# A change to a kernel

A Trainium2 kernel in raw Bass. Each change is traced through the code before it is run; then its result is given, and at the end why.

## The inputs

The reference program's inputs, by name, type and shape:

~~~text
x: float32 [8192, 128]
adj: float32 [8192, 8192]
L0_gnn_gcn_w: float32 [128, 128]
L0_gnn_gcn_b: float32 [128]
L0_gnn_ln_g: float32 [128]
L0_gnn_ln_b: float32 [128]
L0_gnn_w_in: float32 [128, 512]
L0_gnn_conv_w: float32 [256, 4]
L0_gnn_conv_b: float32 [256]
L0_gnn_w_xp: float32 [256, 40]
L0_gnn_w_dt: float32 [8, 256]
L0_gnn_b_dt: float32 [256]
L0_gnn_A_log: float32 [256, 16]
L0_gnn_D_skip: float32 [256]
L0_gnn_w_out: float32 [256, 128]
L0_ffn_W_ih: float32 [512, 128]
L0_ffn_W_hh: float32 [512, 128]
L0_ffn_b_ih: float32 [512]
L0_ffn_b_hh: float32 [512]
L0_ffn_W_lin: float32 [2, 128]
L0_ffn_b_lin: float32 [2]
L0_ffn_fw_att: float32 [1, 128]
L0_ffn_bw_att: float32 [1, 128]
~~~

## The kernel

This version passes the check below. Parts that the changes do not touch are left out, as marked.

~~~python
from contextlib import ExitStack
import numpy as np
import concourse.bass as bass
from concourse import mybir
N = 8192
D = 128
P = 128
CH = 512
NC = N // CH
BLK = N // P
PB = 4
PIECES = BLK // PB
# ... lines 13 to 15 left out
DIRECT = NC - 3
DI = 256
HV = DI // P
DS = 16
TAPS = 4
HALO = TAPS - 1
DR = 8
BC = 2 * DS
XPW = 3 * BC + DR
# ... lines 25 to 28 left out
HS = NSEG // 2
# ... lines 30 to 34 left out
WSIZE = dict(gcn=D, w_in=2 * DI, w_xp=HV * XPW, w_dt=DI, w_out=HV * D, w_ih=4 * D, w_hh=4 * D)
# ... lines 36 to 40 left out
VSIZE = dict(gcn_b=1, ln_g=1, ln_b=1, conv_b=HV, conv_w=HV * TAPS, b_dt=HV, d_skip=HV, fw=1, bw=1,
             a_log=HV * DS, w_lin=2, b_lin=2, go_ih=2, go_hh=2)
VOFF, _o = {}, 0
for _n, _s in VSIZE.items():
# ... lines 45 to 54 stand in the diff
    if isinstance(k, int):
        before = PRE_STEPS * (min(k, NC + 1) - 1) + POST_STEPS * max(0, k - 3)
    else:
        before = (PRE_STEPS + POST_STEPS) * k - (PRE_STEPS + 3 * POST_STEPS)
    names = [s[0] for s in SHARED if (pre and s[2] == "pre") or (post and s[2] == "post")]
    return before + names.index(step)
# ... lines 61 to 73 stand in the diff
    x1_dram = nc.dram_tensor("x1_scratch", (NC, P, CH), F32, kind="Internal").ap()
    xl_dram = nc.dram_tensor("xl_scratch", (NC, P, CH), F32, kind="Internal").ap()
    ctx = ExitStack()
    with ctx:
        def sb(name, shape, dt=F32):
            return ctx.enter_context(nc.sbuf_tensor(name, shape, dt))
        def sem(name):
            return ctx.enter_context(nc.semaphore(name))
        xh = sb("xh", [P, (SEG + 1) * NSEG])
        xn = xh[:, 0:N].rearrange("p (b d) -> p b d", d=D)
        hs = xh[:, :].rearrange("p (t s) -> p t s", s=NSEG)
        ring = sb("ring", [P, RING * PB * CH])
        xls = ring[:, :].rearrange("p (c t) -> p c t", c=NC)
        w_sb = sb("w_sb", [P, WTOT])
# ... lines 88 to 93 stand in the diff
        negbw = sb("negbw", [P, 1])
        go_bias = sb("go_bias", [P, 2])
        bc_parts = [sb(f"bc_parts{i}", [PARTS * BC, CH], BF) for i in range(2)]
        bc_mid = sb("bc_mid", [PARTS * BC, CH], BF)
        hstate = sb("hstate", [P, DS * HV])
        bias_in = sb("bias_in", [PARTS * BC, 2 * P])
# ... lines 100 to 106 stand in the diff
            a = at[0]
            at[0] += n
            assert at[0] <= WORK, at[0]
            return work[:, a:a + n]
        def halves(ap):
            return ap.rearrange("p (h t) -> p h t", h=HV)
        W2 = HV * CH
        dbu = [halves(carve(W2)) for _ in range(2)]
        hb = [halves(carve(W2)) for _ in range(2)]
        hc = [halves(carve(W2)) for _ in range(2)]
        xc = [halves(carve(HV * (HALO + CH + 1))) for _ in range(2)]
        u = [halves(carve(W2)) for _ in range(2)]
        sz = [halves(carve(W2)) for _ in range(2)]
        dt = [halves(carve(W2)) for _ in range(2)]
        dtu = [halves(carve(W2)) for _ in range(2)]
        acc = halves(carve(W2))
        yv = halves(carve(W2))
        pre_only = at[0]
        wa, wb, wc, wd = (halves(carve(W2)) for _ in range(4))
        m1, ht, sq, rs = (carve(CH) for _ in range(4))
        dbc, r1 = carve(CH), carve(CH)
# ... lines 128 to 133 stand in the diff
        x1_all = carve(N)
        inc = [carve(1 + CH) for _ in range(2)]
        wsel = [carve(CH) for _ in range(2)]
        h2 = [carve(CH) for _ in range(2)]
        inc_bw = [carve(CH) for _ in range(2)]
        at[0] = pre_only
        c_in = carve(NSEG)
        tg_c = carve(2 * NSEG)
        tg_c_half = tg_c.rearrange("p (k b s) -> p b k s", k=2, b=2)
        c_st = tg_c[:, NSEG:2 * NSEG]
        sg = [carve(3 * HS) for _ in range(2)]
        ig_fc = [carve(2 * HS) for _ in range(2)]
        tc = [carve(HS) for _ in range(2)]
        diff = carve(2 * (NSEG - 1))
# ... lines 148 to 159 left out
        def V(name, i=0):
            return v_sb[:, VOFF[name] + i:VOFF[name] + i + 1]
        bank = [ctx.enter_context(nc.psum_tensor(f"bank{i}", [P, CH], F32)) for i in range(8)]
        mixed, shared = bank[0], bank[2]
        da = [bank[1][:, :], bank[7][:, :]]
        da_drain = [[xh[:, (4 + HV * i + h) * CH:(5 + HV * i + h) * CH] for h in range(HV)] for i in range(2)]
        y_bank = [bank[0], bank[7]]
        ident = xh[:, CH:CH + P]
        c_sb = [xh[:, (2 + i) * CH:(3 + i) * CH] for i in range(2)]
        b_bank = [bank[3], bank[4]]
        c_bank = [bank[5], bank[6]]
# ... lines 171 to 173 left out
        def sems(names):
            return [sem(n) for n in names.split()]
        consts_in, bias_loaded = sems("consts_in bias_loaded")
        consts_ready, sel_ready, init_done, bias_ready = sems("consts_ready sel_ready init_done bias_ready")
        x_in = [sem(f"x_in{i}") for i in range(XG)]
        adj_in = [sem(f"adj_in{i}") for i in range(RING)]
        xt_in = [sem(f"xt_in{i}") for i in range(2)]
        row_sum, row_mean, row_centred, row_sq = sems("row_sum row_mean row_centred row_sq")
# ... lines 182 to 188 stand in the diff
        rem_dt, sum_dt, dt_ready, dtu_ready = sems("rem_dt sum_dt dt_ready dtu_ready")
        b_ready, c_ready, da_ready, dbu_done = sems("b_ready c_ready da_ready dbu_done")
        scan_done, state_saved, hc_done, y_added = sems("scan_done state_saved hc_done y_added")
        c_copied, y_summed, ident_ready = sems("c_copied y_summed ident_ready")
        skip_ready, y_skip, y_ready = sems("skip_ready y_skip y_ready")
        x1_stored, psq_ready, prstd_ready = sems("x1_stored psq_ready prstd_ready")
        xl_ready, xl_stored, xls_in = sems("xl_ready xl_stored xls_in")
        lstm_init, guess_ready, gates_ready = sems("lstm_init guess_ready gates_ready")
        sg_ready, ig_fc_ready = sems("sg_ready ig_fc_ready")
        cell_ready, tc_ready, hid_ready = sems("cell_ready tc_ready hid_ready")
        agree_ready, agree_sum, flag_ready = sems("agree_ready agree_sum flag_ready")
        flag_seen, check_step = sems("flag_seen check_step")
        logit_ready, wsel_ready, inc_set, inc_ready = sems("logit_ready wsel_ready inc_set inc_ready")
        carry_ready, h2_ready, fwd_done, inc_bw_ready = sems("carry_ready h2_ready fwd_done inc_bw_ready")
        bwd_done, total_ready, x1_in, out_ready, out_done = sems("bwd_done total_ready x1_in out_ready out_done")
        block = ctx.enter_context(nc.Block())
        def iterations(eng, step):
# ... lines 206 to 209 left out
            with eng.Fori(4, NC - 1, 2) as k:
# ... lines 211 to 213 left out
                step(k, k % 2, *flags(k))
        def by_chunk(eng, step):
            for c in range(2):
                step(c, c)
# ... lines 218 to 223 stand in the diff
                dest = xls[:, k - 3, :]
                eng.wait_ge(adj_used, PIECES * NC)
            else:
                dest = xlc
                wait(eng, xl_stored, 16 * (k - 3))
            ops.tensor_tensor(out=dest.rearrange("p (t s) -> p s t", s=SPC), in0=xd.rearrange("p (s t) -> p s t", s=SPC),
                              in1=prs.rearrange("p (s t) -> p s t", s=SPC), op=ALU.mult).then_inc(xl_ready, 1)
        @block.sync
        def _(sp):
            def load_x(g):
                cols = slice(g * GB * D, (g + 1) * GB * D)
                sp.dma_start(xh[:, cols], x_rows[:, cols]).then_inc(x_in[g], 16)
            for g in range(2):
                load_x(g)
            def step(k, par, adj, pre, scan, post):
# ... lines 239 to 247 stand in the diff
                        if isinstance(k, int) and k == 0:
                            if j + 2 < XG:
                                load_x(j + 2)
                            if j == PIECES - 1:
                                sp.dma_start(w_sb[:, :], weights).then_inc(consts_in, 16)
                                sp.dma_start(v_sb[:, :], vectors).then_inc(consts_in, 16)
            iterations(sp, step)
            sp.wait_ge(adj_used, PIECES * NC)
            sp.wait_ge(xl_stored, 16 * DIRECT)
            sp.dma_start(xls[:, 0:DIRECT, :], xl_dram[0:DIRECT].rearrange("c p t -> p c t")).then_inc(xls_in, 16)
            sp.wait_ge(x1_stored, 16 * NC)
            sp.wait_ge(xl_ready, NC)
            sp.dma_start(x1_all.rearrange("p (c t) -> p c t", c=NC), x1_dram.rearrange("c p t -> p c t")).then_inc(x1_in, 16)
            for i in range(NC):
                sp.wait_ge(out_ready, i + 1)
                sp.dma_start(out_t[i], fin_all[:, i * CH:(i + 1) * CH]).then_inc(out_done, 16)
            sp.wait_ge(out_done, 16 * NC)
        @block.tensor
        def _(pe):
            def step(k, par, adj, pre, scan, post):
                if isinstance(k, int) and k == 1:
# ... lines 269 to 274 stand in the diff
                    wait(pe, shared_read, i)
                    out = shared[:, :]
# ... lines 277 to 284 stand in the diff
                    elif name in ("xc0", "xc1", "z0", "z1"):
                        b = ("xc0", "xc1", "z0", "z1").index(name)
                        pe.wait_ge(h_ready, k)
                        ins = [(W("w_in", b * P, (b + 1) * P), ht)]
                    elif name == "dbc":
                        pe.wait_ge(u_ready, k)
                        out = shared[0:XPW, :]
                        ins = [(W("w_xp", h * XPW, (h + 1) * XPW), u[1 - par][:, h, :]) for h in range(HV)]
                    elif name in ("dt0", "dt1"):
                        h = int(name[2])
                        o = WOFF["w_dt"] + h * P
                        ins = [(w_sb[0:XPW, o:o + P], dbc[0:XPW, :])]
# ... lines 297 to 321 stand in the diff
                        spread_c(s)
                def state_sum(n, c):
                    if n == 0:
# ... lines 325 to 331 stand in the diff
                    last.then_inc(y_summed, 1)
                def shared_steps(s, part):
                    for name, slot, stage in SHARED:
                        now = planned(k, s, stage)
                        if now is not None and slot == now + part and (pre if stage == "pre" else post):
                            shared_step(name)
                for s in range(16):
# ... lines 339 to 347 stand in the diff
                    if adj:
                        if s == 0:
                            wait(pe, mixed_copied, k)
                        r = s % RING
                        if not scan:
                            if isinstance(k, int) and k == 0 and s * PB % GB == 0:
                                pe.wait_ge(xn_ready, s * PB // GB + 1)
                        pe.wait_ge(adj_in[r], 16 * (PIECES // RING) * k + 16 * (s // RING + 1))
                        for b in range(PB):
# ... lines 357 to 360 left out
                            last = nc.tensor.matmul(mixed[:, :], xn[:, j, :], a, start=(j == 0), stop=(j == BLK - 1))
                        last.then_inc(adj_used, 1)
# ... lines 363 to 376 left out
            def input_part(t, tau_par, b, alone=False):
                g = gates[b][tau_par]
                nc.tensor.matmul(g[:, 0:BG * HS], bias_w[:, :], bias_cols, start=True, stop=False, skip_group_check=True)
                for q in range(4):
                    last = nc.tensor.matmul(g[:, q * HS:(q + 1) * HS], W("w_ih", q * D, (q + 1) * D),
# ... lines 382 to 385 left out
            def hidden_part(t, tau_par, b, done):
                g = gates[b][tau_par]
                wait(pe, hid_ready, done)
                for q in range(4):
                    last = nc.tensor.matmul(g[:, q * HS:(q + 1) * HS], W("w_hh", q * D, (q + 1) * D),
# ... lines 391 to 427 left out
        def _(act):
# ... lines 429 to 433 left out
            for g in range(XG):
# ... lines 435 to 438 left out
                nc.scalar.activation(sq_rows, xn[:, blk, :], ACT.Square).then_inc(row_sq, 1)
                act.wait_ge(row_var, g + 1)
                nc.scalar.activation(stat[:, 2, blk], stat[:, 1, blk], ACT.Ln,
                                     bias=eps[:, :], scale=1.0 / D).then_inc(row_ln, 1)
                act.wait_ge(row_ln, g + 1)
                nc.scalar.activation(stat[:, 3, blk], stat[:, 2, blk], ACT.Exp,
                                     scale=-0.5).then_inc(row_rstd, 1)
            act.wait_ge(consts_in, 32)
            o = VOFF["a_log"]
            nc.scalar.activation(a_neg[:, :], v_sb[:, o:o + HV * DS], ACT.Exp).then_inc(init_done, 1)
            def step(k, par, adj, pre, scan, post):
                cs, q = k - 2, 1 - par
                def written(name):
                    act.wait_ge(shared_written, shared_index(name, k, pre, post) + 1)
                def pre_part(s):
                    if s == 0:
# ... lines 455 to 485 stand in the diff
                        act.wait_ge(shared_read, shared_index("z1", k, pre, post) + 1)
                        nc.scalar.activation(sz[q], sz[q], ACT.Silu).then_inc(sz_ready, 1)
                        act.preload_act_table_set(LN_EXP)
                    if s == 9:
                        written("dbc")
                        nc.scalar.activation(dbc[0:XPW, :], shared[0:XPW, :], ACT.Copy).then_inc(shared_read, 1)
                        act.wait_ge(shared_read, shared_index("dbc", k, pre, post) + 1)
                        nc.scalar.activation(bc_parts[q][:, :], dbc[0:PARTS * BC, :], ACT.Copy).then_inc(high_ready, 1)
                    if s == 10:
                        for h in range(HV):
                            written(f"dt{h}")
                            nc.scalar.activation(wa[:, h, :], shared[:, :], ACT.Relu, bias=V("b_dt", h)).then_inc(pos_dt, 1)
                            nc.scalar.activation(wb[:, h, :], shared[:, :], ACT.Abs, bias=V("b_dt", h)).then_inc(shared_read, 1)
                    if s == 11:
                        act.wait_ge(shared_read, shared_index("dt1", k, pre, post) + 1)
                        nc.scalar.activation(wb, wb, ACT.Exp, scale=-1.0).then_inc(exp_dt, 1)
                        act.wait_ge(exp_dt, k)
                        nc.scalar.activation(wc, wb, ACT.Identity, bias=1.0).then_inc(one_dt, 1)
                        act.wait_ge(one_dt, k)
                        nc.scalar.activation(wd, wc, ACT.Ln).then_inc(log_dt, 1)
                    if s == 12:
                        act.wait_ge(r1_ready, k)
                        nc.scalar.activation(bc_mid[:, :], r1[0:PARTS * BC, :], ACT.Copy).then_inc(mid_rounded, 1)
                        act.wait_ge(mid_rounded, k)
                        nc.scalar.activation(bc_parts[q][BC:2 * BC, :], bc_mid[BC:2 * BC, :], ACT.Copy).then_inc(mid_ready, 1)
                def post_part(s):
                    if s == 0:
# ... lines 513 to 540 stand in the diff
                        nc.scalar.activation(m1, mixed[:, :], ACT.Copy).then_inc(mixed_copied, 1)
                    if scan:
                        if s == 0:
                            act.wait_ge(dt_ready, cs + 1)
                        for h in range(HV):
                            if drains(k):
                                act.wait_ge(scan_done, HV * DS * cs + (HV * (s - 2) + h + 1))
                            else:
# ... lines 549 to 554 stand in the diff
                        post_part(planned(k, s, "post"))
                if scan and drains(k):
                    copy_c(DS - 1)
            iterations(act, step)
# ... lines 559 to 565 left out
            def run_steps(begin, base):
                with act.Fori(begin, SEG - 1, 2) as t:
                    for e in range(2):
                        for b in range(2):
# ... lines 570 to 574 left out
                            nc.scalar.activation(sg[b][:, 2 * HS:3 * HS], g[:, 3 * HS:4 * HS], ACT.Sigmoid,
                                                 bias=go_bias[:, 1:2])
# ... lines 577 to 586 left out
            def scaled_sum(i, q):
                act.wait_ge(inc_ready, i + 1)
                wait(act, bwd_done, i - 1)
                nc.scalar.activation(inc_bw[q], inc[q][:, 1:CH + 1], ACT.Copy, scale=negbw[:, :]).then_inc(inc_bw_ready, 1)
            def chunk(i, q):
                wait(act, fwd_done, i - 1)
                nc.scalar.activation(h2[q].rearrange("p (s t) -> p t s", s=SPC),
                                     hs[:, 1:SEG + 1, bass.ds(i * SPC, SPC)], ACT.Copy, scale=2.0).then_inc(h2_ready, 1)
                if not (isinstance(i, int) and i == 0):
# ... lines 596 to 600 left out
        def _(pool):
            nc.gpsimd.memset(sel[:, :], 0.0).then_inc(sel_ready, 1)
            view = sel[:, :].rearrange("p (n m) -> p n m", m=P)
            for g in range(PARTS):
# ... lines 605 to 613 stand in the diff
                    if s == 12:
                        pool.wait_ge(log_dt, k)
                        pool.wait_ge(rem_dt, k)
                        nc.gpsimd.tensor_tensor(out=wb, in0=wd, in1=wb, op=ALU.subtract).then_inc(sum_dt, 1)
                    if s == 13:
                        pool.wait_ge(sum_dt, k)
                        pool.wait_ge(pos_dt, HV * k)
                        nc.gpsimd.tensor_tensor(out=dt[q], in0=wa, in1=wb, op=ALU.add).then_inc(dt_ready, 1)
                    if s == 14:
                        pool.wait_ge(dt_ready, k)
                        nc.gpsimd.tensor_tensor(out=dtu[q], in0=dt[q], in1=u[q], op=ALU.mult).then_inc(dtu_ready, 1)
                def post_part(s):
                    if s == 0 and not drains(k):
                        pool.wait_ge(y_added, (DS - 1) * (k - 2))
                        pool.wait_ge(skip_ready, k - 2)
                        nc.gpsimd.tensor_tensor(out=yv, in0=yv, in1=acc, op=ALU.add).then_inc(y_skip, 1)
# ... lines 630 to 652 stand in the diff
                    pool.wait_ge(ident_ready, 1)
                    nc.gpsimd.affine_select(out=ident, in_=ident, compare_op=ALU.not_equal, fill=1.0, base=0,
                                            pattern=[[-1, P]], channel_multiplier=1).then_inc(ident_ready, 1)
# ... lines 656 to 661 stand in the diff
                        add(s - 1)
                    if pre:
                        pre_part(s)
                    if post and s > 0:
                        post_part(planned(k, s, "post"))
                if scan and not drains(k):
                    add(DS - 1)
            iterations(pool, step)
            def chunk(i, q):
# ... lines 671 to 673 left out
                nc.gpsimd.tensor_tensor(out=o, in0=inc_bw[q], in1=o, op=ALU.add).then_inc(bwd_done, 1)
            by_chunk(pool, chunk)
        @block.vector
        def _(dve):
# ... lines 678 to 684 left out
            def spread(k, g):
                return stat[:, k, blocks(g)].unsqueeze(2).broadcast_to([P, GB, D])
# ... lines 687 to 718 left out
            for i in range(PARTS):
# ... lines 720 to 722 left out
                for _ in range(i):
                    link(nc.vector.tensor_tensor(out=full[r], in0=full[r], in1=bias_mid[r, :], op=ALU.subtract))
# ... lines 725 to 729 left out
            def step(k, par, adj, pre, scan, post):
                cs, q = k - 2, 1 - par
                def written(name):
                    dve.wait_ge(shared_written, shared_index(name, k, pre, post) + 1)
                def side_part(slot):
                    s, t = planned(k, slot, "pre"), planned(k, slot, "post")
                    if drains(k):
                        if post and slot == (1 if k == NC else 2):
# ... lines 738 to 768 stand in the diff
                                                op=ALU.subtract).then_inc(r1_ready, 1)
                    if pre and s == 12 and not drains(k):
                        dve.wait_ge(one_dt, k)
                        nc.vector.scalar_tensor_tensor(out=wb, in0=wc, scalar=-1.0, in1=wb, op0=ALU.add,
                                                       op1=ALU.subtract).then_inc(rem_dt, 1)
                    if pre and s == 13:
                        dve.wait_ge(mid_rounded, k)
                        nc.vector.tensor_tensor(out=bc_parts[q][2 * BC:3 * BC, :], in0=r1[2 * BC:3 * BC, :],
                                                in1=bc_mid[2 * BC:3 * BC, :], op=ALU.subtract).then_inc(low_ready, 1)
                def finish_y():
                    dve.wait_ge(skip_ready, k - 2)
                    if k == NC:
                        dve.wait_ge(y_added, (DS - 1) * (NC - 2))
                        nc.vector.tensor_tensor(out=yv, in0=yv, in1=acc, op=ALU.add).then_inc(y_skip, 1)
                    else:
                        dve.wait_ge(y_summed, DS * (k - NC))
                        for h in range(HV):
                            last = nc.vector.tensor_tensor(out=yv[:, h, :], in0=yv[:, h, :], in1=y_bank[h][:, :], op=ALU.add)
# ... lines 787 to 790 left out
                def make_dt(s):
# ... lines 792 to 797 left out
                    if s == 13:
                        dve.wait_ge(sum_dt, k)
                        dve.wait_ge(pos_dt, HV * k)
                        nc.vector.tensor_tensor(out=dt[q], in0=wa, in1=wb, op=ALU.add).then_inc(dt_ready, 1)
                    if s == 14:
                        dve.wait_ge(dt_ready, k)
                        nc.vector.tensor_tensor(out=dtu[q], in0=dt[q], in1=u[q], op=ALU.mult).then_inc(dtu_ready, 1)
                def both(ap):
                    return ap[:, :].unsqueeze(1).broadcast_to([P, HV, CH])
                def make_dbu(n):
                    dve.wait_ge(b_ready, DS * cs + n + 1)
                    wait(dve, scan_done, HV * (DS * cs + n - 1) if isinstance(cs, int) else HV * DS * cs + HV * (n - 1))
                    nc.vector.tensor_tensor(out=dbu[n % 2], in0=dtu[par], in1=both(b_bank[n % 2]),
                                            op=ALU.mult).then_inc(dbu_done, 1)
                def make_hc(n):
                    dve.wait_ge(c_ready, DS * cs + n + 1)
                    dve.wait_ge(scan_done, HV * DS * cs + HV * (n + 1))
# ... lines 815 to 828 stand in the diff
                    dve.wait_ge(dtu_ready, NC)
                    nc.vector.memset(hs[:, 0, :], 0.0)
                    if WARM < SEG:
                        nc.vector.memset(hs[:, SEG - WARM, :], 0.0)
                    nc.vector.memset(c_in, 0.0)
                    nc.vector.memset(passes, 0.0)
                    nc.vector.tensor_tensor(out=tie, in0=V("b_lin", 0), in1=V("b_lin", 1), op=ALU.subtract)
                    nc.vector.memset(c_st, 0.0).then_inc(lstm_init, 1)
                    dve.wait_ge(lstm_init, 1)
                    nc.vector.tensor_tensor(out=wlin, in0=V("w_lin", 1).broadcast_to([P, P]),
                                            in1=V("w_lin", 0).broadcast_to([P, P]), op=ALU.subtract).then_inc(lstm_init, 1)
                if isinstance(k, int) and k == NC + 2:
                    lstm_setup()
                for s in range(16):
                    side_part(s)
                    if not scan:
                        continue
                    if s == 0:
                        dve.wait_ge(dtu_ready, cs + 1)
                        make_dbu(0)
                    if s < DS - 1:
                        make_dbu(s + 1)
                    for h in range(HV):
                        dve.wait_ge(da_ready, HV * DS * cs + (HV * s + h + 1))
# ... lines 853 to 859 stand in the diff
                    if s >= 1:
                        after_scan(s - 1)
                if scan:
                    after_scan(DS - 1)
                if isinstance(k, int) and k == NC + 2:
# ... lines 865 to 871 left out
            def run_steps(begin, base):
# ... lines 873 to 893 left out
            with dve.While(lambda: dve.snap(go_on)):
                pn = dve.snap(pass_no)
                run_steps(0, 2 * SEG * pn + 2 * WARM)
                base = checks * pn + links_before
# ... lines 898 to 1002 left out
~~~

## The check

Each version is built for the chip and then run in the instruction-level simulator with its race detector on. The run must end, and the outputs must be finite and agree with the reference within bounds. A version can fail by a data race, a semaphore race, a deadlock, NaN or inf, wrong values, a read of memory that it has not written, or a refusal by the build. The simulator fills memory that was never written with NaN and refuses most reads of bytes that still belong to an earlier tile. The race detector takes semaphore waits and drains, with what follows from them, as order. Queue order serves between TensorE's matmuls and transposes, except in the row-tile case below; on another engine it does not order a compute instruction's write after an earlier compute instruction's read, whatever the distance. It also counts as data races, when nothing orders them, two engines on one PSUM bank and 32-partition quadrant, reads included; two matmuls from different row tiles of one tiling mode into one bank and quadrant; and two Pool instructions in which different Q7 cores both read or both write the same 16 partitions, the cores being counted from each operand's start partition. A wait on an engine's compute instruction covers its earlier compute instructions. Most reads of SBUF or PSUM bytes last written under another tensor's name are refused, padding included.

## Change 1, to the kernel above

~~~diff
--- before.py
+++ after.py
@@ -45,10 +45,10 @@
     VOFF[_n] = _o
     _o += _s
 VTOT = _o
-SHARED = [("gcn", 0, "pre"), ("mean", 1, "pre"), ("var", 2, "pre"), ("out", 3, "post"),
-          ("pmean", 4, "post"), ("xc0", 5, "pre"), ("xc1", 5.5, "pre"), ("z0", 6, "pre"),
-          ("z1", 6.5, "pre"), ("pvar", 7, "post"), ("dbc", 9, "pre"), ("dt0", 10, "pre"),
-          ("dt1", 10.5, "pre")]
+SHARED = [("gcn", 0, "pre"), ("cen", 1, "pre"), ("var", 2, "pre"), ("xc0", 4, "pre"), ("xc1", 4.5, "pre"),
+          ("z0", 5, "pre"), ("z1", 5.5, "pre"), ("dbc", 9, "pre"), ("dt0", 10, "pre"), ("dt1", 10.5, "pre"),
+          ("out", 11.5, "post"), ("pcen", 12.5, "post"), ("pvar", 13.5, "post")]
+POOL_HC = (3, 8, 10)
 PRE_STEPS = sum(s[2] == "pre" for s in SHARED)
 POST_STEPS = sum(s[2] == "post" for s in SHARED)
 def shared_index(step, k, pre, post):
@@ -61,13 +61,19 @@
 def drains(k):
     return isinstance(k, int) and k >= NC
 def planned(k, s, stage):
-    late = dict(pre=8, post=3)[stage]
+    late = dict(pre=8, post=16)[stage]
     if not drains(k) or s < late:
         return s
     return None if s == late else s - 1
 def wait(eng, sem, value):
     if not (isinstance(value, int) and value <= 0):
         eng.wait_ge(sem, value)
+def hc_count(cs, n, on_pool):
+    per = len(POOL_HC) if on_pool else DS - len(POOL_HC)
+    if isinstance(cs, int) and cs >= NC - 2:
+        assert on_pool
+        return per * (NC - 2) + DS * (cs - (NC - 2)) + n + 1
+    return per * cs + sum((m in POOL_HC) == on_pool for m in range(n + 1))
 def build(nc, adj_t, x_rows, x_t, weights, vectors, lstm_bias, out_t):
     F32, BF, I32 = mybir.dt.float32, mybir.dt.bfloat16, mybir.dt.int32
     ALU, ACT, AX = mybir.AluOpType, mybir.ActivationFunctionType, mybir.AxisListType
@@ -88,6 +94,7 @@
         v_sb = sb("v_sb", [P, VTOT])
         sel = sb("sel", [PARTS * BC, BC * P], BF)
         mean_w = sb("mean_w", [P, P])
+        cen_w = sb("cen_w", [P, P])
         ones_w = sb("ones_w", [P, P])
         eps = sb("eps", [P, 1])
         a_neg = sb("a_neg", [P, HV * DS])
@@ -100,7 +107,7 @@
         bias_mid = sb("bias_mid", [PARTS * BC, P], BF)
         bias_w = sb("bias_w", [PARTS * BC, P], BF)
         flag = sb("flag", [1, 1], I32)
-        WORK = 29 * 1024 + 512
+        WORK = 29 * 1024 + 256
         work = sb("work", [P, WORK])
         at = [0]
         def carve(n):
@@ -128,6 +135,7 @@
         xt = [carve(CH) for _ in range(2)]
         x1c, xd, psq, prs = (carve(CH) for _ in range(4))
         xlc = carve(CH)
+        c_one = carve(CH)
         sq_rows = work[:, 0:GB * D].rearrange("p (b d) -> p b d", d=D)
         stat = work[:, 4096:4096 + 4 * BLK].rearrange("p (k b) -> p k b", k=4)
         at[0] = 0
@@ -182,7 +190,8 @@
         row_var, row_ln, row_rstd, xn_ready = sems("row_var row_ln row_rstd xn_ready")
         adj_used, mixed_copied = sems("adj_used mixed_copied")
         shared_written, shared_read = sems("shared_written shared_read")
-        squared, rstd_ready, hn_ready, h_ready = sems("squared rstd_ready hn_ready h_ready")
+        squared, ln_ready, rstd_ready, h_ready = sems("squared ln_ready rstd_ready h_ready")
+        cen_ready, pool_hc_done = sems("cen_ready pool_hc_done")
         halo_ready, tap_ready, tap_done, u_ready, sz_ready = sems("halo_ready tap_ready tap_done u_ready sz_ready")
         high_ready, r1_ready, mid_rounded, mid_ready, low_ready = sems("high_ready r1_ready mid_rounded mid_ready low_ready")
         pos_dt, exp_dt, one_dt, log_dt = sems("pos_dt exp_dt one_dt log_dt")
@@ -218,6 +227,15 @@
             with eng.Fori(2, NC - 1, 2) as c:
                 step(c, 0)
                 step(c + 1, 1)
+        def wait_hc(eng, cs, n):
+            if n < 0:
+                cs, n = cs - 1, n + DS
+            if isinstance(cs, int) and cs < 0:
+                return
+            if n in POOL_HC or (isinstance(cs, int) and cs >= NC - 2):
+                eng.wait_ge(pool_hc_done, hc_count(cs, n, True))
+            else:
+                eng.wait_ge(hc_done, hc_count(cs, n, False))
         def make_xl(eng, ops, k):
             eng.wait_ge(prstd_ready, k - 2)
             if isinstance(k, int) and k - 3 >= DIRECT:
@@ -239,9 +257,15 @@
                 if post:
                     wait(sp, x1_stored, 16 * (k - 4))
                     sp.dma_start(xt[1 - par], x_t[k - 3]).then_inc(xt_in[1 - par], 16)
+                if isinstance(k, int) and k == NC:
+                    sp.wait_ge(xl_ready, k - 3)
+                    sp.dma_start(xl_dram[k - 4], xlc).then_inc(xl_stored, 16)
                 if adj:
                     for j in range(PIECES):
                         r = j % RING
+                        if j == 2 and not (isinstance(k, int) and k < 4):
+                            sp.wait_ge(xl_ready, k - 3)
+                            sp.dma_start(xl_dram[k - 4], xlc).then_inc(xl_stored, 16)
                         wait(sp, adj_used, PIECES * k + (j - RING + 1))
                         sp.dma_start(ring[:, r * PB * CH:(r + 1) * PB * CH],
                                      adj_t[k, :, j * PB * CH:(j + 1) * PB * CH]).then_inc(adj_in[r], 16)
@@ -269,6 +293,7 @@
                     pe.wait_ge(consts_in, 32)
                     pe.wait_ge(consts_ready, 1)
                     pe.wait_ge(sel_ready, 4)
+                    pe.wait_ge(cen_ready, 2)
                 cs = k - 2
                 def shared_step(name):
                     i = shared_index(name, k, pre, post)
@@ -277,8 +302,8 @@
                     if name == "gcn":
                         pe.wait_ge(mixed_copied, k)
                         ins = [(W("gcn"), m1)]
-                    elif name == "mean":
-                        ins = [(mean_w[:, :], ht)]
+                    elif name == "cen":
+                        ins = [(cen_w[:, :], ht)]
                     elif name == "var":
                         pe.wait_ge(squared, k)
                         ins = [(mean_w[:, :], sq)]
@@ -297,25 +322,28 @@
                     elif name == "out":
                         pe.wait_ge(y_ready, k - 2)
                         ins = [(W("w_out", h * D, (h + 1) * D), yv[:, h, :]) for h in range(HV)]
-                    elif name == "pmean":
-                        ins = [(mean_w[:, :], x1c)]
+                    elif name == "pcen":
+                        ins = [(cen_w[:, :], x1c)]
                     else:
                         pe.wait_ge(psq_ready, k - 2)
                         ins = [(mean_w[:, :], psq)]
                     for n, (a, b) in enumerate(ins):
                         last = nc.tensor.matmul(out, a, b, start=(n == 0), stop=(n == len(ins) - 1))
                     last.then_inc(shared_written, 1)
-                def spread(bank_, used, ready, row, n):
-                    if used is not None:
-                        wait(pe, used, DS * cs + (n - 1))
+                def spread(bank_, ready, row, n):
                     nc.tensor.matmul(bank_[n % 2][:, :], sel[:, row * P:(row + 1) * P],
                                      bc_parts[par][:, :], start=True, stop=True).then_inc(ready, 1)
                 def spread_c(n):
                     if drains(k) and (cs > NC - 2 or n >= 2):
-                        pe.wait_ge(c_copied, DS * (cs - (NC - 2)) + (n - 1))
-                        spread(c_bank, None, c_ready, DS + n, n)
+                        pe.wait_ge(c_copied, hc_count(cs, n - 2, True))
+                    elif n >= 2 and n - 2 in POOL_HC:
+                        pe.wait_ge(c_copied, hc_count(cs, n - 2, True))
                     else:
-                        spread(c_bank, hc_done, c_ready, DS + n, n)
+                        wait_hc(pe, cs, n - 2)
+                    spread(c_bank, c_ready, DS + n, n)
+                def spread_b(n):
+                    wait(pe, dbu_done, DS * cs + (n - 1))
+                    spread(b_bank, b_ready, n, n)
                 def mid_slot(s):
                     shared_steps(s, 0.5)
                     if scan and s > 0:
@@ -325,7 +353,7 @@
                         pe.wait_ge(mixed_copied, NC)
                         pe.wait_ge(ident_ready, 2)
                         pe.wait_ge(y_skip, k - 2)
-                    pe.wait_ge(hc_done, DS * c + n + 1)
+                    wait_hc(pe, c, n)
                     for h in range(HV):
                         last = nc.tensor.matmul(y_bank[h][:, :], ident, hc[n % 2][:, h, :], start=(n == 0),
                                                 stop=(n == DS - 1))
@@ -339,9 +367,9 @@
                     if scan and s == 0:
                         pe.wait_ge(low_ready, cs + 1)
                         pe.wait_ge(mid_ready, cs + 1)
-                        spread(b_bank, dbu_done, b_ready, 0, 0)
+                        spread_b(0)
                     if scan and s < DS - 1:
-                        spread(b_bank, dbu_done, b_ready, s + 1, s + 1)
+                        spread_b(s + 1)
                     if scan and s == 0:
                         spread_c(0)
                     shared_steps(s, 0)
@@ -455,31 +483,44 @@
                         written("gcn")
                         nc.scalar.activation(ht, shared[:, :], ACT.Relu, bias=V("gcn_b")).then_inc(shared_read, 1)
                     if s == 1:
-                        act.wait_ge(shared_read, shared_index("mean", k, pre, post) + 1)
-                        nc.scalar.activation(sq, ht, ACT.Square).then_inc(squared, 1)
+                        written("cen")
+                        nc.scalar.activation(sq, shared[:, :], ACT.Square).then_inc(squared, 1)
+                        nc.scalar.activation(ht, shared[:, :], ACT.Copy).then_inc(shared_read, 1)
                     if s == 2:
                         written("var")
-                        nc.scalar.activation(rs, shared[:, :], ACT.Ln, bias=eps[:, :]).then_inc(shared_read, 1)
+                        nc.scalar.activation(rs, shared[:, :], ACT.Ln, bias=eps[:, :]).then_inc(ln_ready, 1)
+                        act.wait_ge(ln_ready, k)
+                        nc.scalar.activation(shared[:, :], rs, ACT.Exp, scale=-0.5).then_inc(rstd_ready, 1)
+                    if s == 3:
                         act.wait_ge(shared_read, shared_index("var", k, pre, post) + 1)
-                        nc.scalar.activation(rs, rs, ACT.Exp, scale=-0.5).then_inc(rstd_ready, 1)
-                    if s == 3:
-                        act.wait_ge(hn_ready, k)
                         nc.scalar.activation(ht, ht, ACT.Identity, bias=V("ln_b"), scale=V("ln_g")).then_inc(h_ready, 1)
-                    if s == 5:
+                    def tap(i, dest):
+                        for h in range(HV):
+                            if i == 0:
+                                last = nc.scalar.activation(dest[:, h, :], xc[q][:, h, i:i + CH], ACT.Identity,
+                                                            bias=V("conv_b", h), scale=V("conv_w", h * TAPS + i))
+                            else:
+                                last = nc.scalar.activation(dest[:, h, :], xc[q][:, h, i:i + CH], ACT.Copy,
+                                                            scale=V("conv_w", h * TAPS + i))
+                        last.then_inc(tap_ready, 1)
+                    if s == 4:
                         for h in range(HV):
                             written(f"xc{h}")
                             nc.scalar.activation(xc[q][:, h, HALO:HALO + CH], shared[:, :], ACT.Copy).then_inc(shared_read, 1)
                         act.wait_ge(shared_read, shared_index("xc1", k, pre, post) + 1)
                         act.wait_ge(halo_ready, k)
-                        for h in range(HV):
-                            last = nc.scalar.activation(wd[:, h, :], xc[q][:, h, 0:CH], ACT.Identity,
-                                                        bias=V("conv_b", h), scale=V("conv_w", h * TAPS))
-                        last.then_inc(tap_ready, 1)
+                        tap(0, wd)
+                    if s == 5:
+                        tap(1, wa)
                         nc.scalar.activation(xc[1 - q][:, :, 0:HALO], xc[q][:, :, CH:CH + HALO], ACT.Copy).then_inc(halo_ready, 1)
-                    if s == 6:
+                        if post:
+                            act.wait_ge(y_ready, k - 2)
                         for h in range(HV):
                             written(f"z{h}")
                             nc.scalar.activation(sz[q][:, h, :], shared[:, :], ACT.Copy).then_inc(shared_read, 1)
+                    if s == 6:
+                        tap(2, wb)
+                        tap(3, wc)
                     if s == 8:
                         act.wait_ge(tap_done, HALO * k)
                         nc.scalar.activation(u[q], wd, ACT.Silu).then_inc(u_ready, 1)
@@ -513,28 +554,34 @@
                         for h in range(HV):
                             last = nc.scalar.activation(yv[:, h, :], u[q][:, h, :], ACT.Copy, scale=V("d_skip", h))
                         last.then_inc(skip_ready, 1)
-                    if s == 4:
+                    if s == 13:
                         act.wait_ge(shared_read, shared_index("out", k, pre, post) + 1)
                         act.dma_start(x1_dram[k - 3], x1c).then_inc(x1_stored, 16)
-                    if s == 5:
-                        act.wait_ge(shared_read, shared_index("pmean", k, pre, post) + 1)
-                        nc.scalar.activation(psq, xd, ACT.Square).then_inc(psq_ready, 1)
-                    if s == 7:
+                        wait(act, xl_ready, k - 3)
+                        written("pcen")
+                        nc.scalar.activation(psq, shared[:, :], ACT.Square).then_inc(psq_ready, 1)
+                        nc.scalar.activation(xd, shared[:, :], ACT.Copy).then_inc(shared_read, 1)
+                    if s == 14:
                         written("pvar")
                         nc.scalar.activation(prs, shared[:, :], ACT.Ln, bias=eps[:, :]).then_inc(shared_read, 1)
                         act.wait_ge(shared_read, shared_index("pvar", k, pre, post) + 1)
                         nc.scalar.activation(prs, prs, ACT.Exp, scale=-0.5).then_inc(prstd_ready, 1)
-                    if s == 12:
-                        if not (isinstance(k, int) and k - 3 >= DIRECT):
-                            act.wait_ge(xl_ready, k - 2)
-                            act.dma_start(xl_dram[k - 3], xlc).then_inc(xl_stored, 16)
                 def copy_c(n):
                     act.wait_ge(c_ready, DS * cs + n + 1)
-                    act.wait_ge(adj_used, PIECES * NC)
-                    act.wait_ge(hc_done, DS * cs + (n - 1))
-                    nc.scalar.activation(c_sb[n % 2], c_bank[n % 2][:, :], ACT.Copy).then_inc(c_copied, 1)
+                    if drains(k):
+                        act.wait_ge(adj_used, PIECES * NC)
+                        wait_hc(act, cs, n - 2)
+                        dest = c_sb[n % 2]
+                    else:
+                        wait(act, pool_hc_done, hc_count(cs, n, True) - 1)
+                        dest = c_one
+                    nc.scalar.activation(dest, c_bank[n % 2][:, :], ACT.Copy).then_inc(c_copied, 1)
+                def save_state(c, n):
+                    act.wait_ge(scan_done, HV * DS * c + HV * (n + 1))
+                    nc.scalar.activation(hstate[:, HV * n:HV * n + HV], hb[n % 2][:, :, CH - 1],
+                                         ACT.Copy).then_inc(state_saved, 1)
                 for s in range(16):
-                    if scan and drains(k) and s >= 1:
+                    if scan and s >= 1 and (drains(k) or s - 1 in POOL_HC):
                         copy_c(s - 1)
                     if pre and s == 0:
                         act.wait_ge(adj_used, PIECES * k)
@@ -549,6 +596,10 @@
                                 wait(act, scan_done, HV * DS * cs + (HV * (s - 1) + h + 1))
                             nc.scalar.activation(da_drain[s % 2][h] if drains(k) else da[h], dt[par][:, h, :], ACT.Exp,
                                                  scale=a_neg[:, h * DS + s:h * DS + s + 1]).then_inc(da_ready, 1)
+                        if s > 0:
+                            save_state(cs, s - 1)
+                        elif not (isinstance(k, int) and k == 2):
+                            save_state(cs - 1, DS - 1)
                     if pre:
                         pre_part(planned(k, s, "pre"))
                     if post:
@@ -605,9 +656,19 @@
                 pool.wait_ge(sel_ready, g + 1)
                 nc.gpsimd.affine_select(out=view, in_=view, compare_op=ALU.not_equal, fill=1.0, base=-BC * g,
                                         pattern=[[-1, BC], [0, P]], channel_multiplier=1).then_inc(sel_ready, 1)
+            nc.gpsimd.memset(cen_w[:, :], -1.0 / D).then_inc(cen_ready, 1)
+            pool.wait_ge(cen_ready, 1)
+            nc.gpsimd.affine_select(out=cen_w[:, :], in_=cen_w[:, :], compare_op=ALU.not_equal, fill=1.0 - 1.0 / D, base=0,
+                                    pattern=[[-1, P]], channel_multiplier=1).then_inc(cen_ready, 1)
             pool.wait_ge(consts_in, 32)
             def step(k, par, adj, pre, scan, post):
                 cs, q = k - 2, 1 - par
+                def add_tap(s):
+                    i = s - 4
+                    pool.wait_ge(tap_ready, TAPS * (k - 1) + (i + 1))
+                    if i > 1:
+                        pool.wait_ge(tap_done, HALO * (k - 1) + (i - 1))
+                    nc.gpsimd.tensor_tensor(out=wd, in0=wd, in1=(wa, wb, wc)[i - 1], op=ALU.add).then_inc(tap_done, 1)
                 def pre_part(s):
                     if drains(k):
                         return
@@ -630,23 +691,30 @@
                         pool.wait_ge(y_skip, k - 2)
                         pool.wait_ge(sz_ready, k - 2)
                         nc.gpsimd.tensor_tensor(out=yv, in0=yv, in1=sz[q], op=ALU.mult).then_inc(y_ready, 1)
-                    if s == 8 and not (isinstance(k, int) and k == NC + 2):
+                    if s == 15 and not (isinstance(k, int) and k == NC + 2):
                         make_xl(pool, nc.gpsimd, k)
                 def add(n):
-                    pool.wait_ge(hc_done, DS * cs + n + 1)
+                    wait_hc(pool, cs, n)
+                    if n == 1:
+                        wait_hc(pool, cs, 0)
                     if n > 1:
                         pool.wait_ge(y_added, (DS - 1) * cs + (n - 1))
                     nc.gpsimd.tensor_tensor(out=acc, in0=hc[0] if n == 1 else acc, in1=hc[n % 2],
                                             op=ALU.add).then_inc(y_added, 1)
                 def make_hc(n):
-                    pool.wait_ge(c_copied, DS * (cs - (NC - 2)) + n + 1)
+                    pool.wait_ge(c_copied, hc_count(cs, n, True))
                     pool.wait_ge(scan_done, HV * DS * cs + HV * (n + 1))
-                    if n < 2:
-                        pool.wait_ge(y_added, (DS - 1) * (NC - 2))
-                    wait(pool, y_summed, DS * (cs - (NC - 2)) + (n - 1))
-                    nc.gpsimd.tensor_tensor(out=hc[n % 2], in0=hb[n % 2],
-                                            in1=c_sb[n % 2].unsqueeze(1).broadcast_to([P, HV, CH]),
-                                            op=ALU.mult).then_inc(hc_done, 1)
+                    if drains(k):
+                        if n < 2:
+                            pool.wait_ge(y_added, (DS - 1) * (NC - 2))
+                        wait(pool, y_summed, DS * (cs - (NC - 2)) + (n - 1))
+                    elif n >= 2:
+                        pool.wait_ge(y_added, (DS - 1) * cs + max(n - 2, 1))
+                    else:
+                        wait(pool, y_added, (DS - 1) * cs + (n - 1))
+                    c = c_sb[n % 2] if drains(k) else c_one
+                    nc.gpsimd.tensor_tensor(out=hc[n % 2], in0=hb[n % 2], in1=c.unsqueeze(1).broadcast_to([P, HV, CH]),
+                                            op=ALU.mult).then_inc(pool_hc_done, 1)
                 if drains(k) and k == NC:
                     pool.wait_ge(adj_used, PIECES * NC)
                     nc.gpsimd.memset(ident, 0.0).then_inc(ident_ready, 1)
@@ -656,6 +724,10 @@
                 for s in range(16):
                     if post and s == 0:
                         post_part(s)
+                    if scan and not drains(k) and s >= 1 and s - 1 in POOL_HC:
+                        make_hc(s - 1)
+                    if pre and s in (5, 6, 7):
+                        add_tap(s)
                     if scan and drains(k):
                         make_hc(s)
                     elif scan and s >= 2:
@@ -738,31 +810,14 @@
                             finish_y()
                         if pre and s in (12, 13, 14):
                             make_dt(s)
-                    if pre and s == 1:
-                        written("mean")
-                        nc.vector.tensor_tensor(out=ht, in0=ht, in1=shared[:, :], op=ALU.subtract).then_inc(shared_read, 1)
-                    if post and t == 3:
+                    if post and t == 12:
                         written("out")
                         dve.wait_ge(xt_in[q], 8 * (k - 3 - q) + 16)
                         wait(dve, x1_stored, 16 * (k - 3))
                         nc.vector.tensor_tensor(out=x1c, in0=xt[q], in1=shared[:, :], op=ALU.add).then_inc(shared_read, 1)
                     if pre and s == 3:
                         dve.wait_ge(rstd_ready, k)
-                        nc.vector.tensor_tensor(out=ht, in0=ht, in1=rs, op=ALU.mult).then_inc(hn_ready, 1)
-                    if post and t == 4:
-                        written("pmean")
-                        nc.vector.tensor_tensor(out=xd, in0=x1c, in1=shared[:, :], op=ALU.subtract).then_inc(shared_read, 1)
-                    if pre and s in (6, 7):
-                        for i in ((1,) if s == 6 else (2, 3)):
-                            if i == 1:
-                                dve.wait_ge(tap_ready, k)
-                            else:
-                                dve.wait_ge(tap_done, HALO * (k - 1) + (i - 1))
-                            for h in range(HV):
-                                last = nc.vector.scalar_tensor_tensor(
-                                    out=wd[:, h, :], in0=xc[q][:, h, i:i + CH], scalar=V("conv_w", h * TAPS + i),
-                                    in1=wd[:, h, :], op0=ALU.mult, op1=ALU.add)
-                            last.then_inc(tap_done, 1)
+                        nc.vector.tensor_tensor(out=ht, in0=ht, in1=shared[:, :], op=ALU.mult).then_inc(shared_read, 1)
                     if pre and s == 10:
                         dve.wait_ge(high_ready, k)
                         nc.vector.tensor_tensor(out=r1[0:PARTS * BC, :], in0=dbc[0:PARTS * BC, :], in1=bc_parts[q][:, :],
@@ -815,14 +870,8 @@
                     wait(dve, y_added, (DS - 1) * cs + (max(n - 2, 1) if n >= 2 else n - 1))
                     nc.vector.tensor_tensor(out=hc[n % 2], in0=hb[n % 2], in1=both(c_bank[n % 2]),
                                             op=ALU.mult).then_inc(hc_done, 1)
-                    save_state(n)
-                def save_state(n):
-                    nc.vector.tensor_copy(hstate[:, HV * n:HV * n + HV], hb[n % 2][:, :, CH - 1]).then_inc(state_saved, 1)
                 def after_scan(n):
-                    if drains(k):
-                        dve.wait_ge(scan_done, HV * DS * cs + HV * (n + 1))
-                        save_state(n)
-                    else:
+                    if not drains(k) and n not in POOL_HC:
                         make_hc(n)
                 def lstm_setup():
                     dve.wait_ge(adj_used, PIECES * NC)
@@ -853,7 +902,7 @@
                         if h == 0:
                             dve.wait_ge(dbu_done, DS * cs + s + 1)
                             wait(dve, state_saved, DS * cs + (s - 1))
-                            wait(dve, hc_done, DS * cs + (s - 1))
+                            wait_hc(dve, cs, s - 2)
                         nc.vector.tensor_tensor_scan(hb[s % 2][:, h, :], da_drain[s % 2][h] if drains(k) else da[h], dbu[s % 2][:, h, :],
                                                      hstate[:, HV * s + h:HV * s + h + 1],
                                                      ALU.mult, ALU.add).then_inc(scan_done, 1)
~~~

### Trace

1. Hunks in order.
 - `SHARED` reorders: pre gcn 0, cen 1, var 2, xc0 4 to z1 5.5, dbc 9, dt1 10.5; post out 11.5, pcen 12.5, pvar 13.5. `POOL_HC` is (3, 8, 10).
 - `planned`: post late is 16. `hc_count` and `wait_hc` are new.
 - New `cen_w`, `c_one`; `WORK` shrinks. Semaphores `ln_ready`, `cen_ready`, `pool_hc_done` appear; `hn_ready` goes.
 - SP takes over the `xlc` store.
 - PE: cen and pcen, new waits in `spread_c`.
 - ACT: centred square, rstd into PSUM `shared`, all four taps, `copy_c` in the loop, `save_state`.
 - Pool: `cen_w`, `add_tap`, `make_hc` for three states, `make_xl` at 15.
 - DVE: loses mean, taps and state saves; multiplies `ht` by `shared`.

2. Space. Floats: six W2 buffers 6144, `xc` 2·1032 = 2064, u to dtu 8192, acc and yv 2048: `pre_only` = 18448. wa to wd 22544, m1 to rs 24592, dbc and r1 25616, xt 26640, x1c to prs 28688, `xlc` 29200, `c_one` 29712. The limit is 29952, so 240 floats remain. SBUF loses 1024 B on `work` and gains 512 B for `cen_w`.

3. Shared counts. Pre has 10 names and post 3, as `shared_index` needs. Steady order is gcn..dt1 (0..9), out, pcen, pvar (10..12), matching rising slots. At k = NC, pre slots after 8 shift by one: dt1 meets `now + part` 10.5 at s = 11, where out is also at 11.5. The loop over `SHARED` issues dt1 first, so the indices agree. Whether the mid slot runs at k = NC+2 lies in lines left out; it runs for k = NC, which also lacks adj.

4. Layer norm. `cen_w` is -1/D with 1-1/D on the diagonal: symmetric, giving x minus mean. PE waits `cen_ready` 2 at k == 1. ACT `written("cen")` covers PE's read of `ht` before `ht` is overwritten. Var waits both `squared` and `shared_read`. Does Exp into `shared` meet the Ln read? `act.wait_ge(ln_ready, k)` separates them. DVE waits `rstd_ready`, takes one PSUM input, and increments `shared_read`; both xc0 and ACT's Identity wait for it. That ACT wait also follows the Exp read of `rs`, protecting the next chunk's Ln write.

5. Taps. Tap counts are 4 per chunk: at k = 1 Pool waits 2, 3, 4; at k = 5 it waits 18, 19, 20. `tap_done` stays 3 per chunk, and ACT waits `HALO * k` before Silu. Could ACT overwrite wa, wb, wc, wd while chunk k-1's dt work reads them? At s = 0 ACT waits `dt_ready` cs+1 = k-1. That Pool add read wa and wb, and it follows `sum_dt`, which read wd and waited `log_dt` and `rem_dt`, the readers of wc. Ordered.
 Is `xc[1-q]` halo written over ACT's own earlier tap reads? Queue order would not serve, but ACT's `tap_done` wait for k-1 follows Pool's wait on tap 3. The tail read by the halo copy of k-2 is covered by `halo_ready` k-1, awaited in step k-1.

6. `sz[q]` and `yv`. PE's out, which used to imply `y_ready` before z, is now late. The added `act.wait_ge(y_ready, k - 2)` at s = 5 restores that order for `sz[q]`, and for the `u[q]` write at 8 after the skip read. The next step's `yv` write follows PE's out through ACT's `written("pcen")`.

7. `hc` split. DVE makes 13 per chunk and Pool 3. At cs = 0, n = 3, Pool waits `c_copied` 1, `scan_done` 8, `y_added` 1; hc[1]'s earlier reader is add(1), whose count is 1. At n = 8 it waits `y_added` 6, the number of add(6). DVE's hc(5) waits `y_added` 3, which add(3) gives after Pool's hc(3).
 Scan 5 overwrites hb[1]: `wait_hc(dve, cs, 3)` waits Pool. Scan 0 looks back to state 14 of the prior chunk, a DVE state with 12 of its 13 counts.
 `c_one` is overwritten only after `hc_count(cs, n, True) - 1`, the previous Pool product. `spread_c(5)` waits the ACT copy of state 3 before rewriting its bank. Pool reads SBUF only.

8. Drain counts, NC = 16. Copies before k = 16 total 42. At k = 16 state n counts 42+n+1; at k = 17, `spread_c(0)` calls `hc_count(15, -2, True)` = 42+16-1 = 57, state 14's copy. At k = 16 states 0 and 1 look back to cs = 13, still on `hc_done`, so the assert is not met.

9. State saves. At step s ACT saves s-1 after `scan_done`. DVE scan s needs `state_saved` DS·cs+s-1, meaning states through s-2, saved in ACT step s-1. At s = 1 that needs state 15 of the previous chunk, saved by ACT at s = 0. It also covers `hstate` column s. The unsaved last state of chunk 15 has no later scan.

10. Tail. ACT's xd and prs writes follow `wait(act, xl_ready, k - 3)`, so the previous `make_xl` has read them. x1c's rewrite waits `x1_stored`. SP stores index k-4: k = 4..15 give 0..11, k = 16 gives 12, total 13 = DIRECT. `make_xl` waits 16(k-3), exactly the stores issued through step k.

11. Cycles. SP at step k, j = 2 waits Pool's s = 15 of k-1, which needs nothing from later pieces. Pool add_tap at 5 waits ACT 5's second tap, which ACT issues ahead of its `y_ready` wait; before the drain steps `y_ready` is produced earlier on Pool, in slot 0, and its old consumer, out, sat at slot 3. ACT 9's copy of state 8 needs PE mid 8, before dbc waits `u_ready`. PE mid 13 waits ACT 13, whose da(13) needs scan 12 and dbu(13); B spread 13 is issued at s = 12. At k = 16, ACT 5 saves state 4 after scan 4, needing Pool hc(2), already issued before the tap.

12. No fault was found. The riskiest new access is ACT's rstd write into `shared`, closed by `ln_ready`, `rstd_ready` and DVE's `shared_read`; close behind is the early `sz[q]` write, closed by the `y_ready` wait. Remaining doubt lies in lines left out, chiefly the mid-slot call at NC+2. The forecast is a pass.

Verdict before the run: it passes the check (chance of passing: 76 in 100).

### Result

The version passed the check. It also gave the right result on a Trainium2 chip.

## Why change 1 passed

A near version failed with a data race:

~~~text
RaceCondition: Single-core race (core 0)
WRITE(work) without proper synchronization with prior op READ(work) which is Pool instruction #431, but this WRITE is only synchronized with Pool instructions through #430.
Prior Instruction I-4800 :  PL TensorTensor wait:S[adj_used]>=256 out=[dt.float32@ring_set+7168:[[8192, 128], [1, 16], [16, 32]]] in=[dt.float32@work_set+27152:[[29952, 128], [1, 512]], dt.float32@work_set+28176:[[29952, 128], [1, 512]]] op=AluOpType.mult  update:S[xl_ready]++1
[cut]
~~~

From that version to this one:

~~~diff
--- before.py
+++ after.py
@@ -558,4 +558,5 @@
                         act.wait_ge(shared_read, shared_index("out", k, pre, post) + 1)
                         act.dma_start(x1_dram[k - 3], x1c).then_inc(x1_stored, 16)
+                        wait(act, xl_ready, k - 3)
                         written("pcen")
                         nc.scalar.activation(psq, shared[:, :], ACT.Square).then_inc(psq_ready, 1)
~~~

The place most easily broken is the reuse of `xd` and `prs`. ACT now writes both (`xd` from the pcen result, `prs` in slot 14), while Pool's `make_xl`, moved to slot 15, reads both for the previous chunk. The added `wait(act, xl_ready, k - 3)` stands before those writes and orders them.

The near version lacks only that wait. Its message names a Pool multiply reading work at 27152 and 28176, which recount as `xd` and `prs`. It writes ring at 7168 = 14·512, so k - 3 = 14 and k = 17. The unnamed WRITE is likely ACT's copy into `xd` at k = 18. There the missing wait would ask for 15, the count which that very multiply completes.

In slot 15 of k = 17 Pool issues `make_hc(15)` and then `make_xl`. Instruction #430 is therefore likely the product, which PE's `y_summed` chain orders ahead of ACT, while nothing in the printed lines carries #431. At k = 18 Pool has neither scan nor pre work, so no later Pool increment covers it. At earlier steps ACT waits on later Pool work such as `tap_done`, so the message falls at the tail.

The deciding rule is the check's: a wait on an engine's compute instruction covers it and its earlier compute instructions, never a later one.

The trace in hindsight. Step 10 decided it, with "ACT's xd and prs writes follow `wait(act, xl_ready, k - 3)`"; it did not say that the wait is needed at the tail, at k = 18, where it asks for 15. Step 12 ranked the rstd write into `shared` as riskiest, while the near version broke at step 10's line. Steps 3 and 12 left the half-slot call at NC+2 open; the pass settles that it does not stop the run. The drain counts 42 and 57, the 13 stores and the 240 spare floats recount as stated.

To carry over. When a change moves the writer of a single buffer to another engine and its reader to the last slot of a step, check the drain steps, where no later work of the reader's engine is awaited, for an explicit wait on that reader.
